# A change to a kernel

A Trainium2 kernel in raw Bass. Each change is traced through the code before it is run; then its result is given, and at the end why.

## The inputs

From the reference program:

~~~python
kernel_name = 'mk_vit_tower_cls_d1_tok_img512_r4_04ffef'
~~~

The reference program's inputs, by name, type and shape:

~~~text
x: float32 [64, 2, 104, 104]
cls_tok: float32 [1, 1, 128]
L0_tok_gamma: float32 [10, 104, 104]
L0_tok_beta: float32 [10, 104, 104]
L0_tok_W: float32 [128, 10, 8, 8]
L0_tok_b: float32 [128]
L0_attn_x_mark_enc: float32 [32, 128, 4]
L0_attn_x_dec: float32 [32, 64, 128]
L0_attn_x_mark_dec: float32 [32, 64, 4]
L0_attn_edge_index: int32 [2, 1024]
L0_attn_W1: float32 [1, 4]
L0_attn_b1: float32 [4]
L0_attn_W2: float32 [4, 4]
L0_attn_b2: float32 [4]
L0_attn_Wp: float32 [128, 640]
L0_attn_bp: float32 [128]
L0_ffn_ln_g: float32 [128]
L0_ffn_ln_b: float32 [128]
L0_ffn_Wq: float32 [128, 128]
L0_ffn_Wk: float32 [128, 128]
L0_ffn_Wv: float32 [128, 128]
L0_ffn_Wo: float32 [128, 128]
L0_ffn_qn_g: float32 [64]
L0_ffn_kn_g: float32 [64]
L0_ffn_gate_W: float32 [128, 8]
L0_ffn_gate_b: float32 [8]
L0_ffn_W1: float32 [8, 128, 512]
L0_ffn_b1: float32 [8, 512]
L0_ffn_W2: float32 [8, 512, 128]
L0_ffn_b2: float32 [8, 128]
~~~

## The kernel

This version passes the check below. Parts that the changes do not touch are left out, as marked.

~~~python
from contextlib import ExitStack
import concourse.bass as bass
from concourse import mybir
F32 = mybir.dt.float32
F16 = mybir.dt.float16
I32 = mybir.dt.int32
ALU = mybir.AluOpType
ACT = mybir.ActivationFunctionType
AX = mybir.AxisListType
B, C, S = 64, 2, 104
HP, PATCH = 4, 8
NP = S // PATCH
FRAME = S + 2 * HP
NG1 = FRAME // PATCH
SHIFTS = 5
D = 128
TOK = NP * NP + 1
NB = 4
G = B // NB
T = NB * TOK
TH = T // 2
QC = TOK // 2
TILES = T // QC
H, DH = 2, 64
E, FF = 8, 512
CH = FF // D
SLOTS = E * CH
GATE_PARTS = ((0, 1), (1, 4), (4, E))
LAG = 3
NHID, NPART = 3, 4
EPS_TOK, EPS_LN, EPS_L2 = 1e-7, 1e-5, 1e-12
EDGES = 1024
EK = EDGES // 128
STAGE = E * FF // 2
AREA = 23800
LN2_SLOTS = {"cast": 0, "hx": 1, "hx_lo": 2}
GATE_SLOTS = {"turn": 1, "turned": 0}
QK_SLOTS = {"q": 5, "k": 7, "sums": 9, "root0": 9, "root1": 9, "root2": 10, "wide": 12, "cast": 14, "kn": 13}
EARLY_SLOTS = {"fix0": 4, "fix1": 5, "fix2": 7, "fix3": 8, "tok_hi": 10, "mean": 16, "dev": 15, "sq": 17,
               "var": 19, "root0": 19, "root1": 19, "root2": 20, "cast": 23, "xn": 22, "xn_lo": 23, "edges": 27,
               "relu0": 27, "relu1": 28, "relu2": 29, "relu3": 30}
RSQRT_SEED = 0x5F3759DF
W_ROW = 8
MASKED = -1e30
COUNT = C * SHIFTS * S * S
KP = C * PATCH * PATCH
R1, R0 = 4, 4
COL_B1, COL_TB, COL_BP, COL_LNG, COL_LNB, COL_CLS, COL_QN, COL_KN = 0, 32, 33, 34, 35, 36, 37, 38
PACK_A = {"gamma": SHIFTS * NP * NP, "conv_w": SHIFTS * D}
PACK_B = {"beta": SHIFTS * NP * NP, "cols": 39, "scal": 28, "wp": 5 * D, "wv_t": D, "wo": D,
          "wqk": 2 * D, "gate_w": E, "gate_b": E, "b2": E}
def vit_tower(nc, cells1, cells0, pack_a, pack_b, edge, w1, w2, out):
    with ExitStack() as ctx:
        def sb(name, shape, dt=F32):
            return ctx.enter_context(nc.sbuf_tensor(name, shape, dt))
        def sem(name):
            return ctx.enter_context(nc.semaphore(name))
        bank = [ctx.enter_context(nc.psum_tensor(f"pair{i}", [128, 2, 512], F32)) for i in range(4)]
# ... lines 59 to 61 left out
        def flat(pair):
            return pair[:, :, :].rearrange("p b n -> p (b n)")
        def halves(ps):
            return ps[:, :, 0:TH]
        def two(ap):
            return ap.rearrange("p (b n) -> p b n", b=2)
        ht = sb("ht", [128, B * TOK])
        ws = sb("ws", [128, 4 * SLOTS * D // 2])
        w1h, w1l, w2h, w2l = (ws[:, i * SLOTS * D // 2:(i + 1) * SLOTS * D // 2].bitcast(F16) for i in range(4))
# ... lines 71 to 83 left out
        area = sb("area", [128, AREA])
# ... lines 85 to 110 left out
        ROOTS = {"qk": slice(0, 4 * TILES), "ln1": slice(4 * TILES, 5 * TILES), "ln2": slice(5 * TILES, 6 * TILES)}
# ... lines 112 to 121 left out
        gate_dram = nc.dram_tensor("gate_scratch", (E, T), F32, kind="Internal").ap()
        at = [0]
        def take(n, whole=area):
            at[0] += n
            return whole[:, at[0] - n:at[0]]
        N1, N0 = NG1 * B, NP * B
        row1 = [take(N1) for _ in range(R1)]
        row0 = [take(N0) for _ in range(R0)]
        sq1 = [take(N1) for _ in range(2)]
        sum_x, sum_sq, rim_x, rim_sq = (take(N1) for _ in range(4))
        xg = [[take(N0) for _ in range(SHIFTS)] for _ in range(2)]
        assert at[0] <= AREA
        at[0] = 0
        oh = take(2 * EK * D // 2, stage_all).bitcast(F16)
        iota_f, adj_n, adj = (take(D, stage_all) for _ in range(3))
        assert at[0] <= STAGE
        at[0] = 0
        dev, sq, h1 = take(T), take(T), take(4 * T)
        sqk, fix = h1[:, 0:T], h1[:, T:T + NB * NP * NP]
        xh, qs, kb, sqq = (take(T) for _ in range(4))
        xh_h, xh_l = take(T // 2).bitcast(F16), take(T // 2).bitcast(F16)
        w_at = at[0]
        hid = [take(T) for _ in range(NHID)]
        hh = [take(T // 2).bitcast(F16) for _ in range(NPART)]
        hl = [take(T // 2).bitcast(F16) for _ in range(NPART)]
        gbc = take(E * T)
        vp = gbc[0:QC, 0:NB * 512]
        probs = gbc[0:QC, NB * 512:NB * (512 + 6 * QC)]
        assert NB * (512 + 6 * QC) <= (E - 1) * T
        tmp = [take(T) for _ in range(2)]
        pt = [take(6 * QC) for _ in range(2)]
        k_wide = take(TILES * 128)[0:QC, :]
        y32, acc = take(T), take(T)
        yh, yl = take(T // 2).bitcast(F16), take(T // 2).bitcast(F16)
        assert at[0] <= AREA, at[0]
        staged = [stage_all[:, :], area[:, w_at:w_at + STAGE], area[:, w_at + STAGE:w_at + 3 * STAGE]]
        consts_ready, pack_a_in, pack_b_in, edge_in = map(sem, ("consts_ready", "pack_a_in", "pack_b_in", "edge_in"))
        row1_in = [sem(f"row1_in{k}") for k in range(R1)]
        row0_in = [sem(f"row0_in{k}") for k in range(R0)]
        xsum_done, xsq_done, sqsum_done = map(sem, ("xsum_done", "xsq_done", "sqsum_done"))
        fix_step, fixed = map(sem, ("fix_step", "fixed"))
        whi_done, wlo_done, oh_step = map(sem, ("whi_done", "wlo_done", "oh_step"))
        w_in = [sem(f"w_in{k}") for k in range(3)]
        pe_prep, act_prep, dve_prep, pool_prep = map(sem, ("pe_prep", "act_prep", "dve_prep", "pool_prep"))
        stat_step, act_stat, pe_stat, mul_done = map(sem, ("stat_step", "act_stat", "pe_stat", "mul_done"))
        conv_done, tok_done = map(sem, ("conv_done", "tok_done"))
        mean_ps, dev_ready, sq_ready, var_ps = map(sem, ("mean_ps", "dev_ready", "sq_ready", "var_ps"))
        var_out, root_ready, root_step, root_cast = (
            {kind: sem(f"{n}_{kind}") for kind in ROOTS}
            for n in ("var_out", "root_ready", "root_step", "root_cast"))
        tokh_ready, tokl_ready, xn_ready, xnh_ready, xnl_ready = map(
            sem, ("tokh_ready", "tokl_ready", "xn_ready", "xnh_ready", "xnl_ready"))
        g_ps, h1_ready, gcn_ps, h2_ready = map(sem, ("g_ps", "h1_ready", "gcn_ps", "h2_ready"))
        mean2_ps, dev2_ready, sq2_ready, var2_ps = map(sem, ("mean2_ps", "dev2_ready", "sq2_ready", "var2_ps"))
        hx_ready, hxh_ready, hxl_ready, split_step = map(sem, ("hx_ready", "hxh_ready", "hxl_ready", "split_step"))
        q_ps, q_ready, k_ps, k_ready = map(sem, ("q_ps", "q_ready", "k_ps", "k_ready"))
        ss_ready, ss_ps, wide_ready, kn_ready = map(sem, ("ss_ready", "ss_ps", "wide_ready", "kn_ready"))
        vp_ps, vp_ready, score_ps, max_ready = map(sem, ("vp_ps", "vp_ready", "score_ps", "max_ready"))
        nb_ready, exp_ready, rs_ready, p_ready = map(sem, ("nb_ready", "exp_ready", "rs_ready", "p_ready"))
        pt_ps, pt_ready, pv_ps, y_ready = map(sem, ("pt_ps", "pt_ready", "pv_ps", "y_ready"))
        yh_ready, yl_ready = map(sem, ("yh_ready", "yl_ready"))
        logit_ps, lg_step, lge_ready, gate_step = map(sem, ("logit_ps", "lg_step", "lge_ready", "gate_step"))
        gt_ps, gt_ready, gate_out = map(sem, ("gt_ps", "gt_ready", "gate_out"))
        gate_in = [sem(f"gate_in{n}") for n in range(len(GATE_PARTS))]
        hid_ps_ready, hid_ready, hhi_act, hhi_dve = map(sem, ("hid_ps_ready", "hid_ready", "hhi_act", "hhi_dve"))
        hlo_ready, chunk_used, tmp_ready, acc_step = map(sem, ("hlo_ready", "chunk_used", "tmp_ready", "acc_step"))
        half_used, half_ready, out_done = map(sem, ("half_used", "half_ready", "out_done"))
        PREP_PE, PREP_ACT, PREP_DVE = 8, 9, 22
        def col(n):
            return cols[:, n:n + 1]
        def tokens(g):
            return two(ht[:, bass.ds(g * T, T)])
        SCORE = H * 3 * QC
        def score_at(h, c):
            return h * 3 * QC + c * QC, (c + 1) * QC
        def score_ps_at(b):
            return hid_ps[b // 2][0:QC, :, (b % 2) * 3 * QC:(b % 2 + 1) * 3 * QC]
        def hi_on_act(slot):
            return slot % CH > 0
        def his(g, slot):
            return g * (SLOTS - E) + len([n for n in range(slot) if hi_on_act(n)])
        def steps_in(slots, slot):
            return [step for step, n in slots.items() if n == slot]
        def conv_ps(p):
            return (fr_ps, eo_ps)[p % 2]
        block = ctx.enter_context(nc.Block())
        @block.sync
        def _(sp):
            def load1(a):
                if a >= R1:
                    sp.wait_ge(mul_done, SHIFTS * (a - R1 + 1))
                    sp.wait_ge(xsum_done, a - R1 + 2)
                    sp.wait_ge(xsq_done, a - R1 + 2)
                sp.dma_start(row1[a % R1], cells1[a]).then_inc(row1_in[a % R1], 16)
            def load0(p):
                if p >= R0:
                    sp.wait_ge(mul_done, SHIFTS * (p - R0 + 1))
                sp.dma_start(row0[p % R0], cells0[p]).then_inc(row0_in[p % R0], 16)
            load0(0)
            load1(1)
            load1(0)
            for p in range(1, NP):
                load1(p + 1)
                load0(p)
                if p == 1:
                    sp.dma_start(packs["pack_b"][:, :], pack_b).then_inc(pack_b_in, 16)
                if p == W_ROW:
                    sp.wait_ge(pe_prep, PREP_PE)
                    sp.wait_ge(dve_prep, PREP_DVE)
                    sp.dma_start(staged[0], w1[:, 0:STAGE]).then_inc(w_in[0], 16)
            sp.wait_ge(stat_step, 8)
            sp.dma_start(staged[1], w1[:, STAGE:2 * STAGE]).then_inc(w_in[1], 16)
            def gates(g, later=True):
                sp.wait_ge(gt_ready, g + 1)
                sp.dma_start(gate_dram, gt_t[:, :]).then_inc(gate_out, 16)
                sp.wait_ge(gate_out, 16 * (g + 1))
                if later:
                    sp.wait_ge(tmp_ready, g * E)
                for n, (e0, e1) in enumerate(GATE_PARTS):
                    sp.dma_start(gbc[:, e0 * T:e1 * T], gate_dram[e0:e1, :].rearrange("e t -> (e t)")
                                 .partition_broadcast(128)).then_inc(gate_in[n], 16)
            def store(g):
                sp.wait_ge(acc_step, E * (g + 1))
                sp.dma_start(out[:, bass.ds(g * T, T)], acc).then_inc(out_done, 16)
            sp.wait_ge(conv_done, NP)
            sp.dma_start(staged[2], w2).then_inc(w_in[2], 16)
            gates(0, later=False)
            with sp.Fori(1, G - 1) as g:
                store(g - 1)
                gates(g)
            store(G - 2)
            gates(G - 1)
            store(G - 1)
            sp.wait_ge(out_done, 16 * G)
        @block.gpsimd
        def _(pool):
            pool.memset(ident[:, :], 0.0).then_inc(pool_prep, 1)
            pool.memset(mask[:, :], 0.0).then_inc(pool_prep, 1)
            pool.memset(head_m[:, :], 0.0).then_inc(pool_prep, 1)
            pool.iota(iota_f, [[1, D]], base=0, channel_multiplier=0,
                      allow_small_or_imprecise_dtypes=True).then_inc(pool_prep, 1)
            pool.memset(mean_m[:, :], 1.0 / D).then_inc(pool_prep, 1)
            pool.memset(count_m[:, :], 1.0 / COUNT).then_inc(pool_prep, 1)
            for n, v in enumerate((EPS_TOK, EPS_LN, EPS_LN * EPS_LN, EPS_L2)):
                pool.memset(eps[:, n:n + 1], v).then_inc(pool_prep, 1)
            pool.wait_ge(pool_prep, 10)
            for h in range(H):
                pool.memset(head_m[h * DH:(h + 1) * DH, h * DH:(h + 1) * DH], 1.0).then_inc(pool_prep, 1)
            pool.wait_ge(pool_prep, 12)
            pool.affine_select(out=ident[:, :], in_=ident[:, :], compare_op=ALU.not_equal, fill=1.0,
                               base=0, pattern=[[-1, 128]], channel_multiplier=1).then_inc(pool_prep, 1)
            pool.affine_select(out=mask[:, :], in_=mask[:, :], compare_op=ALU.is_ge, fill=MASKED,
                               base=0, pattern=[[-1, QC]], channel_multiplier=1).then_inc(pool_prep, 1)
            pool.memset(mean_16[:, :], 1.0 / D).then_inc(pool_prep, 1)
            pool.wait_ge(pool_prep, 15)
            pool.tensor_copy(ident16[:, :], ident[:, :]).then_inc(pool_prep, 1)
            pool.wait_ge(pool_prep, 16)
            pool.tensor_copy(identb[:, :], ident[0:QC, 0:QC]).then_inc(consts_ready, 1)
            for a in range(NG1):
                pool.wait_ge(row1_in[a % R1], 16 * (a // R1 + 1))
                if a == 0:
                    pool.tensor_copy(sum_x, row1[0]).then_inc(xsum_done, 1)
                    pool.tensor_copy(rim_x, row1[0]).then_inc(xsum_done, 1)
                else:
                    pool.wait_ge(xsum_done, a + 1)
                    pool.tensor_tensor(sum_x, sum_x, row1[a % R1], ALU.add).then_inc(xsum_done, 1)
            pool.tensor_tensor(rim_x, rim_x, row1[NP % R1], ALU.add).then_inc(xsum_done, 1)
            def tokens_lo(g):
                pool.wait_ge(tokh_ready, g + 1)
                pool.tensor_tensor(two(part_l), tokens(g), two(part_h), ALU.subtract).then_inc(tokl_ready, 1)
            tokens_lo(0)
            for i in range(2 * E):
                part, first = (i * FF // STAGE, i * FF % STAGE) if i < E else (2, (i - E) * FF)
                pool.wait_ge(w_in[part], 16)
                hi, lo = (w1h, w1l) if i < E else (w2h, w2l)
                w, src = slice((i % E) * FF, (i % E + 1) * FF), staged[part][:, first:first + FF]
                pool.tensor_copy(hi[:, w], src).then_inc(whi_done, 1)
                pool.wait_ge(whi_done, i + 1)
                pool.tensor_tensor(lo[:, w], src, hi[:, w], ALU.subtract).then_inc(wlo_done, 1)
            tokens_lo(1)
            def weigh(g, later=True, ahead=True):
                for e in range(E):
                    pool.wait_ge(tmp_ready, g * E + e + 1)
                    if e == 0:
                        if later:
                            pool.wait_ge(out_done, 16 * g)
                        pool.tensor_tensor(two(acc), two(tmp[0]), tokens(g), ALU.add).then_inc(acc_step, 1)
                    else:
                        pool.wait_ge(acc_step, g * E + e)
                        pool.tensor_tensor(acc, acc, tmp[e % 2], ALU.add).then_inc(acc_step, 1)
                        if e == 1 and ahead:
                            tokens_lo(g + 2)
            weigh(0, later=False)
            with pool.Fori(1, G - 2) as g:
                weigh(g)
            weigh(G - 2, ahead=False)
            weigh(G - 1, ahead=False)
        @block.scalar
        def _(act):
            act.dma_start(packs["pack_a"][:, :], pack_a).then_inc(pack_a_in, 16)
            act.dma_start(edge_i[:, :], edge).then_inc(edge_in, 16)
            def prep_evac(p):
                if p == 2:
                    act.wait_ge(pe_prep, 1)
                    nc.scalar.activation(conv_u[:, :], hid_ps[0][:, 0, 0:NP * NP], ACT.Copy).then_inc(act_prep, 1)
                    nc.scalar.activation(conv_b[:, :], hid_ps[0][:, 1, 0:NP * NP], ACT.Identity,
                                         bias=col(COL_TB)).then_inc(act_prep, 1)
                    act.wait_ge(dve_prep, 1)
                    nc.scalar.activation(deg[:, 1:2], deg[:, 0:1], ACT.Sqrt).then_inc(act_prep, 1)
                if p == 4:
                    act.wait_ge(pe_prep, 4)
                    nc.scalar.activation(adj, hid_ps[0][:, 0, 0:128], ACT.Copy).then_inc(act_prep, 1)
                if p == 5:
                    act.wait_ge(pe_prep, 6)
                    nc.scalar.activation(gcn_c[:, :], hid_ps[0][:, 0, 128:129], ACT.Identity,
                                         bias=col(COL_BP)).then_inc(act_prep, 1)
                    nc.scalar.activation(wvo[:, 0:D], hid_ps[0][:, 1, 0:D], ACT.Copy).then_inc(act_prep, 1)
                    nc.scalar.activation(wvo[:, D:2 * D], hid_ps[1][:, 1, 0:D], ACT.Copy).then_inc(act_prep, 1)
                if p == 6:
                    act.wait_ge(pe_prep, 8)
                    nc.scalar.activation(att_b[:, 0:3], hid_ps[0][:, 0, 256:259], ACT.Copy).then_inc(act_prep, 1)
                    act.wait_ge(dve_prep, PREP_DVE)
                    nc.scalar.activation(att_b[:, 3:4], hid_ps[0][:, 0, 256:257], ACT.Identity,
                                         scale=gq[:, 1:2]).then_inc(act_prep, 1)
            def squares(a):
                act.wait_ge(row1_in[a % R1], 16 * (a // R1 + 1))
                if a == 0:
                    nc.scalar.activation(sum_sq, row1[0], ACT.Square).then_inc(xsq_done, 1)
                    nc.scalar.activation(rim_sq, row1[0], ACT.Square).then_inc(xsq_done, 1)
                    return
                if a >= 3:
                    act.wait_ge(sqsum_done, a - 2)
                nc.scalar.activation(sq1[a % 2], row1[a % R1], ACT.Square).then_inc(xsq_done, 1)
            def tokens_out(p):
                act.wait_ge(conv_done, p + 1)
                dst = ht[:, :].rearrange("p (b t) -> p t b", t=TOK)[:, 1 + p * NP:1 + (p + 1) * NP, :]
                nc.scalar.activation(dst, flat(conv_ps(p))[:, 0:N0].rearrange("p (j b) -> p j b", b=B),
                                     ACT.Copy).then_inc(tok_done, 1)
# ... lines 360 to 366 left out
            act.wait_ge(pack_b_in, 16)
            nc.scalar.activation(ht[:, :].rearrange("p (b t) -> p t b", t=TOK)[:, 0, :],
                                 col(COL_CLS).broadcast_to([128, B]), ACT.Copy).then_inc(tok_done, 1)
            act.wait_ge(stat_step, 15)
            nc.scalar.activation(stat[:, 5 * B:6 * B], stat[:, 4 * B:5 * B], ACT.Sqrt, bias=eps[:, 0:1]).then_inc(act_stat, 1)
            def var_evac(g, kind, ready, n, scale, at):
                act.wait_ge(ready, g + 1)
                nc.scalar.activation(root_in[:, ROOTS[kind]], fr_ps[0:QC, 0, 0:n], ACT.Identity,
                                     bias=eps[0:QC, at:at + 1], scale=scale).then_inc(var_out[kind], 1)
            def early(g, step):
                if step == "tok_hi":
                    act.wait_ge(fixed, NB * (g + 1))
                    nc.scalar.activation(two(part_h), tokens(g), ACT.Copy).then_inc(tokh_ready, 1)
                if step == "sq":
                    act.wait_ge(dev_ready, g + 1)
# ... lines 382 to 384 left out
                if step[:4] == "relu":
                    c = int(step[4])
                    act.wait_ge(g_ps, g + 1)
                    nc.scalar.activation(two(h1[:, c * T:(c + 1) * T]), halves(fr_ps), ACT.Relu,
                                         bias=scal[:, 4 + c:5 + c], scale=scal[:, c:c + 1]).then_inc(h1_ready, 1)
            def graph(g, step):
                if step == "sq2":
                    act.wait_ge(dev2_ready, g + 1)
                    nc.scalar.activation(sq, dev, ACT.Square).then_inc(sq2_ready, 1)
                if step == "var2":
                    var_evac(g, "ln2", var2_ps, TILES, 1.0 + EPS_LN, 2)
            def queries_keys(g, step):
                if step == "q":
                    act.wait_ge(q_ps, g + 1)
                    nc.scalar.activation(two(sqq), halves(fr_ps), ACT.Square, bias=att_b[:, 0:1]).then_inc(ss_ready, 1)
                    nc.scalar.activation(two(qs), halves(fr_ps), ACT.Identity, bias=att_b[:, 3:4],
                                         scale=gq[:, 1:2]).then_inc(q_ready, 1)
                if step == "k":
                    act.wait_ge(k_ps, g + 1)
                    nc.scalar.activation(two(sqk), halves(fr_ps), ACT.Square, bias=att_b[:, 1:2]).then_inc(ss_ready, 1)
                    nc.scalar.activation(two(kb), halves(fr_ps), ACT.Identity, bias=att_b[:, 1:2]).then_inc(k_ready, 1)
                if step == "sums":
                    var_evac(g, "qk", ss_ps, 4 * TILES, 1.0, 3)
# ... lines 408 to 412 left out
            def values_evac(g, b, later):
                act.wait_ge(vp_ps, g * NB + b + 1)
                if b == 0 and later:
                    act.wait_ge(tmp_ready, g * E - 1)
                nc.scalar.activation(vp[:, b * 512:(b + 1) * 512], hid_ps[b // 2][0:QC, b % 2, :],
                                     ACT.Copy).then_inc(vp_ready, 1)
            def exps(g, b):
                act.wait_ge(nb_ready, g * (NB // 2) + b // 2 + 1)
                for c in range(2):
                    for h in range(H):
                        n = 4 * b + 2 * c + h
                        o0, w = score_at(h, c)
                        nc.scalar.activation(probs[:, b * SCORE + o0:b * SCORE + o0 + w],
                                             score_ps_at(b)[:, h, c * QC:c * QC + w], ACT.Exp,
                                             bias=nbias[:, n:n + 1], scale=rq[:, n:n + 1],
                                             accum_out=sm[:, n:n + 1]).then_inc(exp_ready, 1)
            def y_evac(g, j):
                act.wait_ge(pv_ps, NB * g + 2 * (j + 1))
                nc.scalar.activation(y32[:, j * TH:(j + 1) * TH], hid_ps[0][:, j, 0:TH], ACT.Identity,
                                     bias=att_b[:, 2:3]).then_inc(y_ready, 1)
            def attention(g, later, ahead):
                for b in range(NB):
                    values_evac(g, b, later)
                for b in range(NB):
                    exps(g, b)
                y_evac(g, 0)
                if ahead:
                    graph(g + 1, "sq2")
                y_evac(g, 1)
                if ahead:
                    graph(g + 1, "var2")
                act.wait_ge(lg_step, 3 * (g + 1))
                nc.scalar.activation(lge[:, :], lg[:, :], ACT.Exp).then_inc(lge_ready, 1)
            def experts(g, slot):
                n = g * SLOTS + slot
                act.wait_ge(hid_ps_ready, n + 1)
                if slot >= NHID:
                    act.wait_ge(hlo_ready, n - NHID + 1)
                nc.scalar.activation(two(hid[slot % NHID]), halves(hid_ps[slot % 2]), ACT.Gelu_apprx_tanh,
                                     bias=col(COL_B1 + slot)).then_inc(hid_ready, 1)
                if hi_on_act(slot):
                    if slot >= NPART:
                        act.wait_ge(chunk_used, n - NPART + 1)
                    nc.scalar.activation(two(hh[slot % NPART]), halves(hid_ps[slot % 2]), ACT.Gelu_apprx_tanh,
                                         bias=col(COL_B1 + slot)).then_inc(hhi_act, 1)
            def ffn(g, ahead):
                for slot in range(SLOTS):
                    experts(g, slot)
                    for step in steps_in(LN2_SLOTS, slot):
                        graph(g + 1, step)
                    for step in steps_in(QK_SLOTS, slot):
                        queries_keys(g + 1, step)
                    if ahead:
                        for step in steps_in(EARLY_SLOTS, slot):
                            early(g + 2, step)
# ... lines 468 to 477 left out
            attention(0, False, True)
            with act.Fori(1, G - 1) as g:
                ffn(g - 1, True)
                attention(g, True, True)
# ... lines 482 to 486 left out
        def _(pe):
# ... lines 488 to 527 left out
            def conv(p):
                if p >= 2:
                    pe.wait_ge(tok_done, p - 1)
                for s in range(SHIFTS):
                    pe.wait_ge(mul_done, SHIFTS * p + s + 1)
                    for a, b in ((0, 512), (512, N0)):
                        last = mm(flat(conv_ps(p))[:, a:b], conv_w[:, s * D:(s + 1) * D], xg[p % 2][s][:, a:b],
                                  start=(s == 0), stop=(s == SHIFTS - 1))
                last.then_inc(conv_done, 1)
# ... lines 537 to 542 left out
            def both(lhs, rhs, start=True, stop=True):
                for j in range(2):
                    last = mm(fr_ps[:, j, 0:TH], lhs, rhs[:, j, :], start=start, stop=stop)
                return last
            def of_xn(w_hi, w_lo, stop=True):
                both(w_hi, two(part_h), stop=False)
                both(w_hi, two(part_l), start=False, stop=False)
                return both(w_lo, two(part_h), start=False, stop=stop)
            def means(src):
                for t in range(TILES):
                    last = mm(fr_ps[0:QC, 0, t:t + 1], src[:, t * QC:(t + 1) * QC], mean_m[:, 0:1],
                              start=True, stop=True)
                return last
# ... lines 556 to 568 left out
            def early(g, step, later=True):
                if step == "mean":
# ... lines 571 to 573 left out
                    both(mean_16[:, :], two(part_h), stop=False)
                    both(mean_16[:, :], two(part_l), start=False).then_inc(mean_ps, 1)
                if step == "var":
                    pe.wait_ge(sq_ready, g + 1)
# ... lines 578 to 583 left out
            def graph(g, step):
# ... lines 585 to 592 left out
                if step == "mean2":
                    pe.wait_ge(h2_ready, g + 1)
                    both(mean_m[:, :], tokens(g)).then_inc(mean2_ps, 1)
                if step == "var2":
                    pe.wait_ge(sq2_ready, g + 1)
# ... lines 598 to 600 left out
            def of_hx(c):
                both(wqk_h[:, c:c + D], two(xh_h), stop=False)
                both(wqk_h[:, c:c + D], two(xh_l), start=False, stop=False)
                return both(wqk_l[:, c:c + D], two(xh_h), start=False)
# ... lines 605 to 622 left out
            def values(g, b, later):
                if b == 0 and later:
                    pe.wait_ge(hhi_act, his(g, 0) - 1)
                if b == 2 and later:
                    pe.wait_ge(hhi_act, his(g, 0))
                for k in range(2):
                    t = 2 * b + k
                    for n, (x_part, w_part) in enumerate(((xh_h, wvo_h), (xh_l, wvo_h), (xh_h, wvo_l))):
                        last = mm(hid_ps[b // 2][0:QC, b % 2, k * H * D:(k + 1) * H * D],
                                  x_part[:, t * QC:(t + 1) * QC], w_part[:, :], start=(n == 0), stop=(n == 2))
                last.then_inc(vp_ps, 1)
# ... lines 634 to 650 left out
            def turn_probs(g, b, later):
                pe.wait_ge(p_ready, g * NB + b + 1)
                if b >= 2:
                    pe.wait_ge(pt_ready, g * NB + b - 1)
                elif later:
                    pe.wait_ge(tmp_ready, g * E)
                for n in range(3 * H):
                    last = tr(eo_ps[0:QC, b % 2, n * QC:(n + 1) * QC],
                              probs[:, b * SCORE + n * QC:b * SCORE + (n + 1) * QC], ident[0:QC, 0:QC])
                last.then_inc(pt_ps, 1)
            def weigh(g, b):
                pe.wait_ge(pt_ready, g * NB + b + 1)
                for k in range(2):
                    for h in range(H):
                        v0 = b * 512 + k * H * D + h * D
                        p0 = h * 3 * QC + k * TOK
                        y0 = (b % 2) * TOK
                        last = mm(hid_ps[0][:, b // 2, y0 + k * QC:y0 + TOK], vp[:, v0:v0 + D],
                                  pt[b % 2][0:QC, p0:p0 + TOK - k * QC],
                                  start=(k == 0 and h == 0), stop=(k == 1 and h == H - 1))
                last.then_inc(pv_ps, 1)
            def gates(g, step):
                if step == "turn":
                    pe.wait_ge(gate_step, 3 * (g + 1))
                    for t in range(TILES):
                        b, m = t // NB, t % NB
                        last = tr(eo_ps[0:E, b, m * QC:(m + 1) * QC], gts[:, t * E:(t + 1) * E], ident[0:QC, 0:QC])
                    last.then_inc(gt_ps, 1)
            def attention(g, later, ahead):
                def graph_of(*steps):
                    if ahead:
                        for step in steps:
                            graph(g + 1, step)
# ... lines 684 to 720 left out
            def experts_out(g, m):
                n = g * SLOTS + m
                pe.wait_ge(hlo_ready, n + 1)
                if m == 0:
                    pe.wait_ge(gt_ready, g + 1)
                if m and m % CH == 0:
                    pe.wait_ge(half_ready, g * E + m // CH)
                w = slice(m * D, (m + 1) * D)
                for j in range(2):
                    if j and m and m % CH == 0:
                        pe.wait_ge(tmp_ready, g * E + m // CH)
                    for i, (lhs, rhs) in enumerate(((w2h, hh[m % NPART]), (w2h, hl[m % NPART]), (w2l, hh[m % NPART]))):
                        last = mm(eo_ps[:, j, 0:TH], lhs[:, w], rhs[:, j * TH:(j + 1) * TH],
                                  start=(m % CH == 0 and i == 0), stop=(m % CH == CH - 1 and i == 2))
                    if j == 0 and m % CH == CH - 1:
                        last.then_inc(half_used, 1)
                last.then_inc(chunk_used, 1)
            def ffn(g, ahead):
                for slot in range(SLOTS + LAG):
                    if slot < SLOTS:
                        experts_in(g, slot)
                        for step in steps_in(LN2_SLOTS, slot):
                            graph(g + 1, step)
                        for step in steps_in(GATE_SLOTS, slot):
                            gates(g, step)
                        for step in steps_in(QK_SLOTS, slot):
                            queries_keys(g + 1, step)
                        if ahead:
                            for step in steps_in(EARLY_SLOTS, slot):
                                early(g + 2, step)
                    else:
                        values(g + 1, slot - SLOTS, True)
                    if slot >= LAG:
                        experts_out(g, slot - LAG)
# ... lines 755 to 779 left out
        def _(dve):
            v = nc.vector
            def prepare(p):
# ... lines 783 to 790 left out
                if p == 2:
                    dve.wait_ge(pe_prep, 2)
                    v.tensor_reduce(deg[:, 0:1], hid_ps[1][:, 0, 0:D], AX.X, ALU.add).then_inc(dve_prep, 1)
                    dve.wait_ge(act_prep, 3)
                    v.reciprocal(deg[:, 2:3], deg[:, 1:2]).then_inc(dve_prep, 1)
# ... lines 796 to 800 left out
                if p == 5:
                    dve.wait_ge(pe_prep, 5)
                    for k in range(4):
                        src = hid_ps[1][:, 0, k * D:(k + 1) * D]
                        for c in range(4):
# ... lines 806 to 808 left out
                            else:
                                dve.wait_ge(dve_prep, 4 + 4 * (k - 1) + c + 1)
                                v.scalar_tensor_tensor(dst, src, w, dst, ALU.mult, ALU.add).then_inc(dve_prep, 1)
                    dve.wait_ge(act_prep, 7)
                    for n, (src, hi, lo) in enumerate((
# ... lines 814 to 823 left out
            def square_sum(a):
                dve.wait_ge(xsq_done, a + 2)
                if a >= 2:
                    dve.wait_ge(sqsum_done, a - 1)
                v.tensor_tensor(sum_sq, sum_sq, sq1[a % 2], ALU.add).then_inc(sqsum_done, 1)
                if a == NP:
                    v.tensor_tensor(rim_sq, rim_sq, sq1[a % 2], ALU.add).then_inc(sqsum_done, 1)
            for p in range(NP):
                dve.wait_ge(row0_in[p % R0], 16 * (p // R0 + 1))
# ... lines 833 to 851 left out
            for n, (whole, rim) in enumerate(((sum_x, rim_x), (sum_sq, rim_sq))):
                for a, full, side in ((whole, sums, side_sums), (rim, rims, side_rims)):
                    v.tensor_reduce(full[:, n * B:(n + 1) * B], a.rearrange("p (c b) -> p b c", b=B),
                                    AX.X, ALU.add).then_inc(stat_step, 1)
                    v.tensor_tensor(side[:, n * B:(n + 1) * B], a[:, 0:B], a[:, N1 - B:N1], ALU.add).then_inc(stat_step, 1)
            dve.wait_ge(stat_step, 8)
            v.scalar_tensor_tensor(rims, rims, -2.0, side_rims, ALU.mult, ALU.add).then_inc(stat_step, 1)
            dve.wait_ge(stat_step, 9)
            v.scalar_tensor_tensor(side_sums, side_sums, -2.0, rims, ALU.mult, ALU.add).then_inc(stat_step, 1)
            dve.wait_ge(stat_step, 10)
            v.scalar_tensor_tensor(stat[:, 0:2 * B], sums, 5.0, side_sums, ALU.mult, ALU.add).then_inc(stat_step, 1)
            dve.wait_ge(pe_stat, 1)
            v.tensor_copy(stat[:, 2 * B:3 * B], hid_ps[0][:, 0, 0:B]).then_inc(stat_step, 1)
# ... lines 865 to 878 left out
            def roots(g, kind, n):
                x, y, t = (buf[:, ROOTS[kind]] for buf in (root_in, root, root_t))
                if n == 0:
                    dve.wait_ge(var_out[kind], g + 1)
                    v.tensor_scalar(y.bitcast(I32), x.bitcast(I32), -0.5, float(RSQRT_SEED),
                                    ALU.mult, ALU.add).then_inc(root_step[kind], 1)
                dve.wait_ge(root_step[kind], 9 * g + 3 * n + 1)
                v.scalar_tensor_tensor(t, y, -0.5, y, ALU.mult, ALU.mult).then_inc(root_step[kind], 1)
                dve.wait_ge(root_step[kind], 9 * g + 3 * n + 2)
                v.tensor_tensor(t, t, x, ALU.mult).then_inc(root_step[kind], 1)
                dve.wait_ge(root_step[kind], 9 * g + 3 * n + 3)
                v.scalar_tensor_tensor(y, t, 1.5, y, ALU.add, ALU.mult).then_inc(
                    root_step[kind] if n < 2 else root_ready[kind], 1)
            def early(g, step):
                if step[:3] == "fix":
                    b = int(step[3])
                    fix_b, h_b = fix[:, b * NP * NP:(b + 1) * NP * NP], ht[:, bass.ds(g * T + (b * TOK + 1), NP * NP)]
                    v.scalar_tensor_tensor(fix_b, conv_u[:, :], img[:, bass.ds(g * NB + (B + b), 1)], conv_b[:, :],
                                           ALU.mult, ALU.add).then_inc(fix_step, 1)
                    dve.wait_ge(fix_step, NB * g + (b + 1))
                    v.scalar_tensor_tensor(h_b, h_b, img[:, bass.ds(g * NB + b, 1)], fix_b,
                                           ALU.mult, ALU.add).then_inc(fixed, 1)
                if step == "dev":
                    dve.wait_ge(mean_ps, g + 1)
                    v.tensor_tensor(two(dev), tokens(g), halves(fr_ps), ALU.subtract).then_inc(dev_ready, 1)
                if step[:4] == "root":
                    roots(g, "ln1", int(step[4]))
                if step == "xn":
                    dve.wait_ge(root_cast["ln1"], g + 1)
                    v.tensor_tensor(two(dev), two(dev), halves(fr_ps), ALU.mult).then_inc(xn_ready, 1)
                    dve.wait_ge(xn_ready, g + 1)
                    v.tensor_copy(part_h, dev).then_inc(xnh_ready, 1)
# ... lines 911 to 913 left out
            def graph(g, step):
                if step == "h2":
                    dve.wait_ge(gcn_ps, g + 1)
                    v.scalar_tensor_tensor(tokens(g), halves(fr_ps), gcn_c[:, 0:1], tokens(g),
                                           ALU.add, ALU.add).then_inc(h2_ready, 1)
                if step == "dev2":
                    dve.wait_ge(mean2_ps, g + 1)
                    dve.wait_ge(h2_ready, g + 1)
                    v.tensor_tensor(two(dev), tokens(g), halves(fr_ps), ALU.subtract).then_inc(dev2_ready, 1)
                if step == "roots2":
                    for n in range(3):
                        roots(g, "ln2", n)
                if step == "hx":
                    dve.wait_ge(root_cast["ln2"], g + 1)
                    v.scalar_tensor_tensor(two(xh), two(dev), col(COL_LNG), halves(fr_ps),
                                           ALU.mult, ALU.mult).then_inc(hx_ready, 1)
                    dve.wait_ge(hx_ready, g + 1)
# ... lines 931 to 934 left out
            def queries_keys(g, step):
                if step[:4] == "root":
                    roots(g, "qk", int(step[4]))
                if step == "kn":
                    dve.wait_ge(root_cast["qk"], g + 1)
                    v.tensor_tensor(two(kb), two(kb), halves(fr_ps), ALU.mult).then_inc(kn_ready, 1)
            def maxima(g, m):
                dve.wait_ge(score_ps, g * (NB // 2) + m + 1)
                mx4 = mx[:, 8 * m:8 * m + 8].rearrange("p (i c h) -> p c i h", c=2, h=H)
                ps = hid_ps[m][0:QC, :, 0:2 * 3 * QC].rearrange("p h (i n) -> p i h n", i=2)
                for c in range(2):
                    v.tensor_reduce(mx4[:, c], ps[:, :, :, c * QC:(2 * c + 1) * QC],
                                    AX.X, ALU.max).then_inc(max_ready, 1)
                dve.wait_ge(max_ready, 2 * (g * (NB // 2) + m + 1))
                v.scalar_tensor_tensor(nbias[:, 8 * m:8 * m + 8], mx[:, 8 * m:8 * m + 8], -1.0,
                                       rq[:, 8 * m:8 * m + 8], ALU.mult, ALU.mult).then_inc(nb_ready, 1)
            def normalise(g, b):
                dve.wait_ge(exp_ready, 4 * (g * NB + b + 1))
                v.reciprocal(rs[:, 4 * b:4 * b + 4], sm[:, 4 * b:4 * b + 4]).then_inc(rs_ready, 1)
                dve.wait_ge(rs_ready, g * NB + b + 1)
                for c in range(2):
                    for h in range(H):
                        o0, w = score_at(h, c)
                        p = probs[:, b * SCORE + o0:b * SCORE + o0 + w]
                        n = 4 * b + 2 * c + h
                        last = v.tensor_scalar(p, p, rs[:, n:n + 1], None, ALU.mult)
                last.then_inc(p_ready, 1)
            def turned(g, b):
                dve.wait_ge(pt_ps, g * NB + b + 1)
                if b >= 2:
                    dve.wait_ge(pv_ps, g * NB + b - 1)
                v.tensor_copy(pt[b % 2][0:QC, :], eo_ps[0:QC, b % 2, 0:SCORE]).then_inc(pt_ready, 1)
            def y_parts(g, j):
                half = slice(j * TH, (j + 1) * TH)
                dve.wait_ge(y_ready, 2 * g + j + 1)
                v.tensor_copy(yh[:, half], y32[:, half]).then_inc(yh_ready, 1)
                dve.wait_ge(yh_ready, 2 * g + j + 1)
                v.tensor_tensor(yl[:, half], y32[:, half], yh[:, half], ALU.subtract).then_inc(yl_ready, 1)
            def attention(g, later, ahead):
                maxima(g, 0)
                maxima(g, 1)
# ... lines 976 to 980 left out
                normalise(g, 3)
                if ahead:
                    graph(g + 1, "h2")
                turned(g, 2)
                turned(g, 3)
                y_parts(g, 0)
                if ahead:
                    graph(g + 1, "dev2")
                y_parts(g, 1)
                dve.wait_ge(logit_ps, g + 1)
                lg3 = lg[:, :].rearrange("p (t e) -> p t e", e=E)
                v.tensor_tensor(lg3, eo_ps[0:QC, 0, 0:TILES * E].rearrange("p (t e) -> p t e", e=E),
                                gate_bs.unsqueeze(1).broadcast_to([QC, TILES, E]), ALU.add).then_inc(lg_step, 1)
                dve.wait_ge(lg_step, 3 * g + 1)
                v.tensor_reduce(gm[:, 0:TILES], lg3, AX.X, ALU.max).then_inc(lg_step, 1)
                dve.wait_ge(lg_step, 3 * g + 2)
                v.tensor_tensor(lg3, lg3, gm[:, 0:TILES].unsqueeze(2).broadcast_to([QC, TILES, E]),
                                ALU.subtract).then_inc(lg_step, 1)
                if ahead:
                    roots(g + 1, "ln2", 0)
                dve.wait_ge(lge_ready, g + 1)
                lge3 = lge[:, :].rearrange("p (t e) -> p t e", e=E)
                v.tensor_reduce(gm[:, TILES:2 * TILES], lge3, AX.X, ALU.add).then_inc(gate_step, 1)
                dve.wait_ge(gate_step, 3 * g + 1)
                v.reciprocal(gm[:, 0:TILES], gm[:, TILES:2 * TILES]).then_inc(gate_step, 1)
                dve.wait_ge(gate_step, 3 * g + 2)
                v.tensor_tensor(gts[:, :].rearrange("p (t e) -> p t e", e=E), lge3,
                                gm[:, 0:TILES].unsqueeze(2).broadcast_to([QC, TILES, E]),
                                ALU.mult).then_inc(gate_step, 1)
                if ahead:
                    roots(g + 1, "ln2", 1)
                    roots(g + 1, "ln2", 2)
            def gates(g, step, later):
                if step == "turned":
                    dve.wait_ge(gt_ps, g + 1)
                    if later:
                        dve.wait_ge(gate_out, 16 * g)
                    v.tensor_copy(two(gt_t[:, :]), halves(eo_ps)[0:E]).then_inc(gt_ready, 1)
            def experts(g, slot):
                n = g * SLOTS + slot
                dve.wait_ge(hid_ready, n + 1)
                if slot >= NPART:
                    dve.wait_ge(chunk_used, n - NPART + 1)
                if hi_on_act(slot):
                    dve.wait_ge(hhi_act, his(g, slot + 1))
                else:
                    v.tensor_copy(hh[slot % NPART], hid[slot % NHID]).then_inc(hhi_dve, 1)
                    dve.wait_ge(hhi_dve, g * E + slot // CH + 1)
                v.tensor_tensor(hl[slot % NPART], hid[slot % NHID], hh[slot % NPART], ALU.subtract).then_inc(hlo_ready, 1)
            def weigh(g, e):
                dve.wait_ge(half_used, g * E + e + 1)
                part = [n for n, (e0, e1) in enumerate(GATE_PARTS) if e0 <= e < e1][0]
                dve.wait_ge(gate_in[part], 16 * (g + 1))
                if e >= 2:
                    dve.wait_ge(acc_step, g * E + e - 1)
                for j, done in enumerate((half_ready, tmp_ready)):
                    if j:
                        dve.wait_ge(chunk_used, g * SLOTS + (e + 1) * CH)
                    v.scalar_tensor_tensor(tmp[e % 2][:, j * TH:(j + 1) * TH], eo_ps[:, j, 0:TH], b2_s[:, e:e + 1],
                                           gbc[:, e * T + j * TH:e * T + (j + 1) * TH], ALU.add, ALU.mult).then_inc(done, 1)
            def expert_slot(g, slot):
                if slot >= LAG and (slot - LAG) % CH == CH - 1:
                    weigh(g, (slot - LAG) // CH)
                if slot < SLOTS:
                    experts(g, slot)
            def ffn(g, successor=True, ahead=True, later=True):
                for slot in range(SLOTS + LAG):
                    expert_slot(g, slot)
                    for step in steps_in(GATE_SLOTS, slot):
                        gates(g, step, later)
                    if successor:
                        for step in steps_in(LN2_SLOTS, slot):
                            graph(g + 1, step)
                        for step in steps_in(QK_SLOTS, slot):
                            queries_keys(g + 1, step)
                    if ahead:
                        for step in steps_in(EARLY_SLOTS, slot):
                            early(g + 2, step)
            for step in EARLY_SLOTS:
                early(0, step)
            for step in ("h2", "dev2", "roots2", "hx", "hx_lo"):
                graph(0, step)
            for slot in range(SLOTS):
                for step in steps_in(QK_SLOTS, slot):
                    queries_keys(0, step)
                for step in steps_in(EARLY_SLOTS, slot):
                    early(1, step)
            attention(0, False, True)
            ffn(0, later=False)
            attention(1, True, True)
            with dve.Fori(2, G - 1) as g:
                ffn(g - 1)
                attention(g, True, True)
            ffn(G - 2, ahead=False)
            attention(G - 1, True, False)
            ffn(G - 1, successor=False, ahead=False)
def kernel(**inputs):
    import numpy as np
    import concourse.bacc as bacc
    from concourse.bass_utils import run_bass_kernel_spmd
    def a(name):
        return np.asarray(inputs[name])
    def pack(layout, parts):
        for name, n in layout.items():
            assert parts[name].shape == (128, n), name
        return np.ascontiguousarray(np.concatenate([parts[name] for name in layout], axis=1))
# ... lines 1087 to 1090 left out
    def patches(v):
        return v.reshape(SHIFTS, C, NP, PATCH, NP, PATCH).transpose(1, 3, 5, 0, 2, 4).reshape(KP, -1)
    vectors = [a("L0_ffn_b1").reshape(-1, D), a("L0_tok_b"), a("L0_attn_bp"), a("L0_ffn_ln_g"), a("L0_ffn_ln_b"),
               a("cls_tok").reshape(1, D), np.tile(a("L0_ffn_qn_g"), H), np.tile(a("L0_ffn_kn_g"), H)]
# ... lines 1095 to 1098 left out
    pack_b = pack(PACK_B, {
        "beta": patches(a("L0_tok_beta")),
        "cols": np.concatenate([v.reshape(-1, D) for v in vectors]).T,
        "scal": np.tile(np.concatenate(scalars), (128, 1)),
        "wp": a("L0_attn_Wp").reshape(D, D, 5).transpose(1, 2, 0).reshape(D, -1),
        "wv_t": a("L0_ffn_Wv").T, "wo": a("L0_ffn_Wo"), "wqk": np.concatenate([a("L0_ffn_Wq"), a("L0_ffn_Wk")], axis=1),
        "gate_w": a("L0_ffn_gate_W"), "gate_b": np.tile(a("L0_ffn_gate_b"), (128, 1)),
# ... lines 1106 to 1112 left out
    args = [nc.dram_tensor(n, v.shape, mybir.dt.from_np(v.dtype), kind="ExternalInput").ap() for n, v in arrays.items()]
    args.append(nc.dram_tensor("tower_out", (D, B * TOK), F32, kind="ExternalOutput").ap())
# ... lines 1115 to 1118 left out
~~~

## The check

Each version is built for the chip and then run in the instruction-level simulator with its race detector on. The run must end, and the outputs must be finite and agree with the reference within bounds. A version can fail by a data race, a semaphore race, a deadlock, NaN or inf, wrong values, a read of memory that it has not written, or a refusal by the build. The simulator fills memory that was never written with NaN and refuses most reads of bytes that still belong to an earlier tile. The race detector takes semaphore waits and drains, with what follows from them, as order. Queue order serves between TensorE's matmuls and transposes, except in the row-tile case below; on another engine it does not order a compute instruction's write after an earlier compute instruction's read, whatever the distance. It also counts as data races, when nothing orders them, two engines on one PSUM bank and 32-partition quadrant, reads included; two matmuls from different row tiles of one tiling mode into one bank and quadrant; and two Pool instructions in which different Q7 cores both read or both write the same 16 partitions, the cores being counted from each operand's start partition. A wait on an engine's compute instruction covers its earlier compute instructions. Most reads of SBUF or PSUM bytes last written under another tensor's name are refused, padding included.

## Change 1, to the kernel above

~~~diff
--- before.py
+++ after.py
@@ -151,7 +151,7 @@
         tmp = [take(T) for _ in range(2)]
         pt = [take(6 * QC) for _ in range(2)]
         k_wide = take(TILES * 128)[0:QC, :]
-        y32, acc = take(T), take(T)
+        y32 = take(T)
         yh, yl = take(T // 2).bitcast(F16), take(T // 2).bitcast(F16)
         assert at[0] <= AREA, at[0]
         staged = [stage_all[:, :], area[:, w_at:w_at + STAGE], area[:, w_at + STAGE:w_at + 3 * STAGE]]
@@ -184,8 +184,8 @@
         gt_ps, gt_ready, gate_out = map(sem, ("gt_ps", "gt_ready", "gate_out"))
         gate_in = [sem(f"gate_in{n}") for n in range(len(GATE_PARTS))]
         hid_ps_ready, hid_ready, hhi_act, hhi_dve = map(sem, ("hid_ps_ready", "hid_ready", "hhi_act", "hhi_dve"))
-        hlo_ready, chunk_used, tmp_ready, acc_step = map(sem, ("hlo_ready", "chunk_used", "tmp_ready", "acc_step"))
-        half_used, half_ready, out_done = map(sem, ("half_used", "half_ready", "out_done"))
+        hlo_ready, chunk_used, tmp_ready = map(sem, ("hlo_ready", "chunk_used", "tmp_ready"))
+        half_used, half_ready, base_done, out_done = map(sem, ("half_used", "half_ready", "base_done", "out_done"))
         PREP_PE, PREP_ACT, PREP_DVE = 8, 9, 22
         def col(n):
             return cols[:, n:n + 1]
@@ -240,19 +240,18 @@
                 for n, (e0, e1) in enumerate(GATE_PARTS):
                     sp.dma_start(gbc[:, e0 * T:e1 * T], gate_dram[e0:e1, :].rearrange("e t -> (e t)")
                                  .partition_broadcast(128)).then_inc(gate_in[n], 16)
-            def store(g):
-                sp.wait_ge(acc_step, E * (g + 1))
-                sp.dma_start(out[:, bass.ds(g * T, T)], acc).then_inc(out_done, 16)
+            def base(g):
+                sp.wait_ge(h2_ready, g + 1)
+                if g:
+                    sp.wait_ge(out_done, 16 * (E * (g - 1) + 1))
+                sp.dma_start(out[:, g * T:(g + 1) * T], ht[:, g * T:(g + 1) * T]).then_inc(base_done, 16)
             sp.wait_ge(conv_done, NP)
             sp.dma_start(staged[2], w2).then_inc(w_in[2], 16)
-            gates(0, later=False)
-            with sp.Fori(1, G - 1) as g:
-                store(g - 1)
-                gates(g)
-            store(G - 2)
-            gates(G - 1)
-            store(G - 1)
-            sp.wait_ge(out_done, 16 * G)
+            for g in range(G):
+                base(g)
+                gates(g, later=g > 0)
+            sp.wait_ge(base_done, 16 * G)
+            sp.wait_ge(out_done, 16 * E * G)
         @block.gpsimd
         def _(pool):
             pool.memset(ident[:, :], 0.0).then_inc(pool_prep, 1)
@@ -303,19 +302,14 @@
                 for e in range(E):
                     pool.wait_ge(tmp_ready, g * E + e + 1)
                     if e == 0:
-                        if later:
-                            pool.wait_ge(out_done, 16 * g)
-                        pool.tensor_tensor(two(acc), two(tmp[0]), tokens(g), ALU.add).then_inc(acc_step, 1)
-                    else:
-                        pool.wait_ge(acc_step, g * E + e)
-                        pool.tensor_tensor(acc, acc, tmp[e % 2], ALU.add).then_inc(acc_step, 1)
-                        if e == 1 and ahead:
-                            tokens_lo(g + 2)
-            weigh(0, later=False)
-            with pool.Fori(1, G - 2) as g:
-                weigh(g)
-            weigh(G - 2, ahead=False)
-            weigh(G - 1, ahead=False)
+                        pool.wait_ge(base_done, 16 * (g + 1))
+                    if e or later:
+                        pool.wait_ge(out_done, 16 * (g * E + e))
+                    pool.dma_start(out[:, g * T:(g + 1) * T], tmp[e % 2], accum_op=ALU.add).then_inc(out_done, 16)
+                    if e == 1 and ahead:
+                        tokens_lo(g + 2)
+            for g in range(G):
+                weigh(g, later=g > 0, ahead=g < G - 2)
         @block.scalar
         def _(act):
             act.dma_start(packs["pack_a"][:, :], pack_a).then_inc(pack_a_in, 16)
@@ -1027,25 +1021,25 @@
                     v.tensor_copy(hh[slot % NPART], hid[slot % NHID]).then_inc(hhi_dve, 1)
                     dve.wait_ge(hhi_dve, g * E + slot // CH + 1)
                 v.tensor_tensor(hl[slot % NPART], hid[slot % NHID], hh[slot % NPART], ALU.subtract).then_inc(hlo_ready, 1)
-            def weigh(g, e):
+            def weigh(g, e, later):
                 dve.wait_ge(half_used, g * E + e + 1)
                 part = [n for n, (e0, e1) in enumerate(GATE_PARTS) if e0 <= e < e1][0]
                 dve.wait_ge(gate_in[part], 16 * (g + 1))
-                if e >= 2:
-                    dve.wait_ge(acc_step, g * E + e - 1)
+                if e >= 2 or later:
+                    dve.wait_ge(out_done, 16 * (g * E + e - 1))
                 for j, done in enumerate((half_ready, tmp_ready)):
                     if j:
                         dve.wait_ge(chunk_used, g * SLOTS + (e + 1) * CH)
                     v.scalar_tensor_tensor(tmp[e % 2][:, j * TH:(j + 1) * TH], eo_ps[:, j, 0:TH], b2_s[:, e:e + 1],
                                            gbc[:, e * T + j * TH:e * T + (j + 1) * TH], ALU.add, ALU.mult).then_inc(done, 1)
-            def expert_slot(g, slot):
+            def expert_slot(g, slot, later):
                 if slot >= LAG and (slot - LAG) % CH == CH - 1:
-                    weigh(g, (slot - LAG) // CH)
+                    weigh(g, (slot - LAG) // CH, later)
                 if slot < SLOTS:
                     experts(g, slot)
             def ffn(g, successor=True, ahead=True, later=True):
                 for slot in range(SLOTS + LAG):
-                    expert_slot(g, slot)
+                    expert_slot(g, slot, later)
                     for step in steps_in(GATE_SLOTS, slot):
                         gates(g, step, later)
                     if successor:
~~~

### Trace

1. The diff, in order.
 - Area layout: `acc` goes; `y32` keeps its place and `yh`, `yl` move down by T.
 - Semaphores: `acc_step` goes, `base_done` arrives.
 - SP: `store` becomes `base(g)`, copying `ht` group g into `out`; the Fori becomes an unrolled loop of `base`, `gates`.
 - Pool: the adds into `acc` become accumulating DMAs from `tmp[e % 2]` into `out`, counted on `out_done`; the loop is unrolled.
 - DVE: `weigh` waits on `out_done` in place of `acc_step`, with `later` passed through `expert_slot`.

2. Numbers. NP = 13, TOK = 170, T = 680, QC = 85, TILES = 8, G = 16, E = 8. `out` has 10880 columns, which is 16 × 680, so each slice `g*T:(g+1)*T` stays inside both `out` and `ht`.

3. Do the moved `yh`, `yl` land on bytes in use? `w_at` is 11T = 7480. `hid`, `hh`, `hl` end at 12240, `gbc` at 17680, `tmp` at 19040, `pt` at 20060, `k_wide` at 21084, `y32` at 21764. `yh` and `yl` now fill 21764 to 22444. The early layout ends at 3584 + 3328 + 1792 + 3584 + 8320 = 20608, and `staged[2]` ends at 13624. Neither reaches 21764. The new total is 680 words lower under `AREA`, which is unchanged.

4. Does `base(g)` read final data? `sp.wait_ge(h2_ready, g + 1)` follows the `scalar_tensor_tensor(tokens(g), ...)` that writes all 680 columns of group g and increments `h2_ready`. The printed later uses of `tokens(g)` read it (`mean2`, `dev2`); later `fix` and `h2` steps write other groups' columns. The source is thus the value the old `tokens(g)` add used. The hidden parts of `graph` and `early` are not judged.

5. Can two `base` copies share `base_done` in flight, so that a count mixes them? For g = 1, SP waits `out_done` ≥ 16·(0 + 1) = 16. That increment comes from the Pool DMA (0, 0), issued after `pool.wait_ge(base_done, 16)`. For g = 2 it waits 16·9 = 144, and DMA (1, 0) is the ninth, issued after `base_done` ≥ 32. For g = 15 it waits 16·113, and (14, 0) is the 113th. One copy is in flight at a time, as the Trainium skill's DMA page asks when it warns that two DMAs on one semaphore can fill each other's count.

6. Are the accumulates ordered? The same page warns that an accumulating DMA reads its destination and writes later with nothing held in between. (0, 0) waits `base_done` 16 only, and no earlier accumulate exists. (0, 1) waits `out_done` 16, (0, 7) waits 112, (1, 0) waits `base_done` 32 and `out_done` 128, (15, 7) waits 16·127. Every accumulate follows the full completion of the one before, and each value can only be met by finished DMAs.

7. Is the operand legal? The DMA is fp32 to fp32, SBUF to DRAM, issued from GpSimd, and accumulation during DMA belongs to that queue by the skill's DMA page. No destination element is named twice. `tmp` is read after `pool.wait_ge(tmp_ready, g * E + e + 1)`; that increment sits on the second half, and a wait on it covers the first half on the same engine.

8. Is `tmp` overwritten while a DMA still reads it? With n = gE + e, DVE writing n must know that DMA n − 2 is complete, which is count n − 1. `dve.wait_ge(out_done, 16 * (g * E + e - 1))` gives exactly that: e = 2 at g = 0 waits 16; e = 0 at g = 1 waits 112, so DMA index 6 is done; e = 1 waits 128; (15, 0) waits 16·119. At g = 0, e < 2, no DMA has used `tmp`. `ffn(0, later=False)` is the only call without `later`, matching the condition.

9. Removing `store(g - 1)` removes SP's wait on `acc_step` ≥ 8g before `gates(g)`. Does the write of `gate_dram` now race the earlier broadcasts that read it? `gates(1)` waits `gt_ready` ≥ 2, made by DVE in `ffn(1)` at slot 0. DVE has by then run all of `ffn(0)`, whose `weigh` steps waited `gate_in[0..2]` ≥ 16. The broadcasts are complete on that path. Generally `gt_ready` g + 1 follows all waits for `gate_in` 16g.

10. `gbc` overwrite: `sp.wait_ge(tmp_ready, g * E)` remains and covers DVE's reads for g − 1. `vp` and `probs` share `gbc`. Their readers precede `gt_ready`: DVE's `y_parts` waits `y_ready`, which follows `pv_ps`, and `turned` comes later in DVE order. `gt_t` itself is still guarded by `gate_out`.

11. Does SP's new order lock? `base(0)` needs only h2 of group 0, done before attention(0). `gates(0)` then feeds the experts. `base(1)` needs h2 of group 1, issued inside attention(0), and DMA (0, 0), which needs `gate_in[0]` of group 0, already issued. `gates(1)` is needed only by DVE's `weigh(1, 0)`. At g = 15, `base` needs DMA (14, 0), whose gates were issued one trip earlier. No cycle shows.

12. Pool against DVE: at e = 1 the DMA is issued before `tokens_lo(g + 2)`, which waits for ACT's `tok_hi` at slot 10 of `ffn(g)`. ACT there needs `fixed`, made by DVE at slots 4 to 8. DVE's e = 2 (slot 14) needs DMA 0 and e = 3 (slot 18) needs DMA 1, neither behind `tokens_lo`. Progress holds. The calls are `tokens_lo(2)` to `tokens_lo(15)` since `ahead=g < G - 2`, as before.

13. Values: `out` takes ht + tmp0, then tmp1 to tmp7, in the same fp32 order as `acc` did. The end waits, `base_done` 256 and `out_done` 16·128 = 2048, match 16 copies and 128 accumulates.

14. Forecast: no fault appears on the printed lines. The riskiest new access is the read-modify-write of `out` behind `base` and other accumulates; `pool.wait_ge(base_done, 16 * (g + 1))` with `pool.wait_ge(out_done, 16 * (g * E + e))` closes it. A pass is expected, with a little doubt left for hidden lines.

Verdict before the run: it passes the check (chance of passing: 86 in 100).

### Result

The version passed the check. It also gave the right result on a Trainium2 chip.

## Why change 1 passed

A near version failed with a data race:

~~~text
RaceCondition: Single-core race (core 0)
WRITE(area) without proper synchronization with prior op READ(area) that updates out_done to 112, but this WRITE only waited on out_done >= 96. The prior op is SDMA packets on SWDGE queue 0 (qPoolDynamic) engines 0,1,2,3,4,5,6,7,8,9,10,11,12,13,14,15 (#6 on engine 0).
Prior Instruction I-446 :  PL DMACopy wait:S[out_done]>=96 out=[dt.float32@tower_out_set:[[10880, 128], [1, 680]]] in=[dt.float32@area_set+17680:[[23800, 128], [1, 680]]] queue=qPoolDynamic mode=Copy oob_is_err=True cce_op=AluOpType.add single_packet=False ant_dge_precooked=False  update:S[out_done]+=16
[cut]
~~~

From that version to this one:

~~~diff
--- before.py
+++ after.py
@@ -1022,9 +1022,9 @@
                     dve.wait_ge(hhi_dve, g * E + slot // CH + 1)
                 v.tensor_tensor(hl[slot % NPART], hid[slot % NHID], hh[slot % NPART], ALU.subtract).then_inc(hlo_ready, 1)
-            def weigh(g, e):
+            def weigh(g, e, later):
                 dve.wait_ge(half_used, g * E + e + 1)
                 part = [n for n, (e0, e1) in enumerate(GATE_PARTS) if e0 <= e < e1][0]
                 dve.wait_ge(gate_in[part], 16 * (g + 1))
-                if e >= 2:
+                if e >= 2 or later:
                     dve.wait_ge(out_done, 16 * (g * E + e - 1))
                 for j, done in enumerate((half_ready, tmp_ready)):
@@ -1033,12 +1033,12 @@
                     v.scalar_tensor_tensor(tmp[e % 2][:, j * TH:(j + 1) * TH], eo_ps[:, j, 0:TH], b2_s[:, e:e + 1],
                                            gbc[:, e * T + j * TH:e * T + (j + 1) * TH], ALU.add, ALU.mult).then_inc(done, 1)
-            def expert_slot(g, slot):
+            def expert_slot(g, slot, later):
                 if slot >= LAG and (slot - LAG) % CH == CH - 1:
-                    weigh(g, (slot - LAG) // CH)
+                    weigh(g, (slot - LAG) // CH, later)
                 if slot < SLOTS:
                     experts(g, slot)
             def ffn(g, successor=True, ahead=True, later=True):
                 for slot in range(SLOTS + LAG):
-                    expert_slot(g, slot)
+                    expert_slot(g, slot, later)
                     for step in steps_in(GATE_SLOTS, slot):
                         gates(g, step, later)
~~~

The easiest place to break is the reuse of `tmp[e % 2]` when a new group begins. Rule, from the code and the message: the DVE write for expert n = g·E + e must follow the Pool DMA that read the same half, index n − 2, whose completion brings `out_done` to 16·(n − 1).

The version holds because `if e >= 2 or later:` guards `dve.wait_ge(out_done, 16 * (g * E + e - 1))`. At g = 1, e = 0 that is 112.

The near version tested `e >= 2` alone. DVE's last wait was then the one at g = 0, e = 7: 16·6 = 96. The message says the write "only waited on out_done >= 96", against a read that updates `out_done` to 112. Its source `area_set+17680` is `tmp[0]` (12240 + 5440). The reader I-446 waits 96, so it is DMA (0, 6). The writer is not printed; DVE's (1, 0) is likely.

The passing kernel also tested only `e >= 2`. There SP ran `store(g - 1)`, waiting `acc_step` ≥ 8g, before `gates(g)`, so `gate_in` reached DVE only after Pool had finished with both halves. Removing `store` removed that path.

The accumulates into `out` are serialised by `out_done`, as the skill's DMA page demands. The near version on a chip: not run.

The trace in hindsight. The forecast was right. Step 8 decided it, reaching 112 for g = 1, e = 0, the very value in the near version's message.

Step 6 is false in "(0, 0) waits `base_done` 16 only": it also waits `tmp_ready` ≥ 1.

Step 11 is false in "`gates(1)` is needed only by DVE's `weigh(1, 0)`": `weigh(1, 1)` to `weigh(1, 7)` wait on its `gate_in` too, and `gates(2, "turned", …)` waits `gate_out` ≥ 32, which it supplies. Neither alters the conclusion.

The other numbers recount. The doubts about left-out lines of `graph` and `early` in step 4 are settled by the pass and the chip run.

To carry over. When accumulation moves from a compute engine to DMAs that read double-buffered tiles, recompute the reuse wait for the first two writes of each later group, and check whether a removed store had ordered them through another semaphore.
